# A change to a kernel

A Trainium2 kernel in raw Bass. Each change is traced through the code before it is run; then its result is given, and at the end why.

## The inputs

From the reference program:

~~~python
kernel_name = 'mk_adaln_d2_jaxref_r8_8c1278'
~~~

The reference program's inputs, by name, type and shape:

~~~text
L0_attn_x: float32 [8, 256, 128]
L0_attn_W_dkv: float32 [128, 32]
L0_attn_W_uk: float32 [32, 512]
L0_attn_W_uv: float32 [32, 512]
L0_attn_W_dq: float32 [128, 64]
L0_attn_W_uq: float32 [64, 512]
L0_attn_W_qr: float32 [64, 256]
L0_attn_W_kr: float32 [128, 32]
L0_attn_W_out: float32 [512, 128]
L0_attn_idx_wq: float32 [128, 256]
L0_attn_idx_wk: float32 [128, 64]
L0_attn_idx_w: float32 [4]
L0_attn_raw_delta: float32 [16]
L0_ffn_wqkv: float32 [2, 128, 1536]
L0_ffn_q_scale: float32 [2, 64]
L0_ffn_k_scale: float32 [2, 64]
L0_ffn_wo: float32 [2, 512, 128]
L0_ffn_ln_g: float32 [2, 128]
L0_ffn_ln_b: float32 [2, 128]
L0_ffn_w1: float32 [2, 128, 682]
L0_ffn_b1: float32 [2, 682]
L0_ffn_w2: float32 [2, 341, 128]
L0_ffn_b2: float32 [2, 128]
L0_c: float32 [8, 128]
L0_wmod: float32 [128, 768]
L1_attn_W_qkv: float32 [384, 128]
L1_attn_b_qkv: float32 [384]
L1_attn_W_out: float32 [128, 128]
L1_attn_b_out: float32 [128]
L1_ffn_gate_w: float32 [16, 128]
L1_ffn_expert_bias: float32 [16]
L1_ffn_w_gate: float32 [16, 128, 128]
L1_ffn_w_up: float32 [16, 128, 128]
L1_ffn_w_down: float32 [16, 128, 128]
L1_ffn_shared_gate_w: float32 [128, 128]
L1_ffn_shared_up_w: float32 [128, 128]
L1_ffn_shared_down_w: float32 [128, 128]
L1_c: float32 [8, 128]
L1_wmod: float32 [128, 768]
~~~

## The kernel

This version passes the check below. Parts that the changes do not touch are left out, as marked.

~~~python
import math
from contextlib import ExitStack
import numpy as np
import concourse.bass as bass
from concourse import mybir
F32 = mybir.dt.float32
BF16 = mybir.dt.bfloat16
U32 = mybir.dt.uint32
ALU = mybir.AluOpType
ACT = mybir.ActivationFunctionType
AX = mybir.AxisListType
P = 128
B, L, D = 8, 256, 128
NB = 2
PASSES = B // NB
NT = NB * L // P
W = NB * L
H, DH, DR, DC, DQ = 8, 64, 32, 32, 64
IH = 4
LW, RANKS = 64, 32
GT = L - LW
GP = 4
NG = GT // GP
GF = DC + 2 * DR
WIN = 64
HID = 341
SETUP = ("weights_loaded", "cols_set", "setup_exp", "c_act_ready", "delta_ready", "delta_sin", "mod_mm", "absorb_mm",
         "setup_done", "dve_setup_step", "act_setup_step")
ACROSS = ("x_loaded", "y_stored")
HC = [128, 128, 85]
E1, TOPK = 16, 8
H1, D1 = 16, 8
WMAX = 192
EXCLUDED, FORWARD, TAKEN = -3.0e38, -1.0e30, -3.4e38
MASKED = -1.0e30
SCALE_A = float(DH + DR) ** -0.5
SCALE_1 = 1.0 / math.sqrt(D1)
ROUTE = 2.826
LN_AND_EXP = "natural_log_exp_and_others"
LN_SHIFT = 65536.0
def shape_constants():
# ... lines 42 to 50 left out
    rank = np.arange(LW, LW + RANKS).astype(f)[None, :] * np.tile(theta, 2)[:, None]
# ... lines 52 to 81 left out
    c["pick"] = np.tile(np.eye(E1, dtype=f), (3, 1))
    c["source"] = (np.arange(P)[:, None] + np.array([[0, P]])).astype(f)
    return c
class Steps:
    def __init__(self, eng, sem):
        self.eng, self.sem, self.n = eng, sem, 0
    def mark(self, ins):
        ins.then_inc(self.sem, 1)
        self.n += 1
        return self.n
    def wait(self, n=None):
        self.eng.wait_ge(self.sem, self.n if n is None else n)
    def link(self, ins):
        self.mark(ins)
        self.wait()
def program(nc, A, out, idx_scratch, score_scratch):
    ctx = ExitStack()
    with ctx:
        def sb(name, shape, dt=F32):
            return ctx.enter_context(nc.sbuf_tensor(name, shape, dt))
        done = ctx.enter_context(nc.semaphore("pass_done"))
        go = {n: ctx.enter_context(nc.semaphore("go_" + n)) for n in ("sp", "act", "dve", "pe")}
        sems = {}
        def sig(name):
            if name not in sems:
                sems[name] = ctx.enter_context(nc.semaphore(name))
            return sems[name]
        SAf = sb("SAf", [P, 4096])
        loads = []
        def weight(name, shape, src=None):
            t = sb("w_" + name, shape)
            loads.append((t[tuple(slice(None) for _ in shape)], A[name] if src is None else src))
            return t
        ident = weight("ident", [P, P])
        rank_a = weight("rank_a", [GF, RANKS])
# ... lines 117 to 216 left out
        topi = sb("topi", [P, NT, RANKS], U32)
        topb = sb("topb", [P, NT, RANKS], BF16)
        kto = sb("kto", [P, 4096])
        irel = kto[:, 1024:4096].rearrange("p (k h n) -> p k h n", k=NT, h=IH)
        hot0 = kto[:, 0:3072].bitcast(BF16)
        oTa = kto[:, 3072:4096].rearrange("p (i n) -> p i n", i=2)
        kT = kto[:, 0:2048].rearrange("p (i n) -> p i n", i=4)
        k1T, q1T = kto[:, 0:W], kto[:, W:2 * W]
        q_own = kto[:, 2 * W:6 * W].rearrange("p (s h n) -> p s h n", s=4, h=4)
        oT = kto[:, 2048:4096].rearrange("p (i n) -> p i n", i=4)
        hot1 = big[:, 0:LW * RANKS // 2].bitcast(BF16)
        wide = sb("wide", [P, GT * RANKS])
        gath = wide[0:GF, :]
        idxb = [wide[:, 3072:6144].bitcast(BF16), SAf[:, 1024:4096].bitcast(BF16)]
        og = wide[0:DC, 0:GT * H].rearrange("p (t h) -> p t h", h=H)
        qiT = wide[:, 0:1024].rearrange("p (i n) -> p i n", i=2)
        kiT = wide[:, 1024:1536]
        vt = wide[:, 0:3072].rearrange("p (b c n) -> p b c n", b=NB, c=3)
        hh = wide[:, 3072:4608].rearrange("p (c n) -> p c n", c=3)
        qk_own = [big[:, 0:1024]] + [wide[:, c:c + 1024] for c in (3072, 4096, 5120)]
        v_own = wide[:, 0:NT * H1 * 32].rearrange("p (k g j n) -> p k g j n", k=NT, g=4, j=4)
        moe_g = wide[:, 2048:3072].rearrange("p (s n) -> p s n", s=2)
        moe_h = wide[:, 3072:4096].rearrange("p (s n) -> p s n", s=2)
        PT = sb("PT", [P, 4, 512])
        qk_part = [PT[:, 2 * s:2 * s + 2, :].rearrange("p u n -> p (u n)") for s in range(2)]
        mx = sb("mx", [P, 16, H])
        nb = sb("nb", [P, 16, H])
        ls = sb("ls", [P, 16, H])
        rl = sb("rl", [P, 16, H])
        ssq = sb("ssq", [P, NT, 2 * H])
        rs = sb("rs", [P, NT, 2 * H])
        cqs = sb("cqs", [P, NT, H])
        rt = sb("rt", [P, 8, NT * E1])
        rsm = sb("rsm", [P, 4 * NT + 8 * NT])
        combT = sb("combT", [E1, W])
        ps = ctx.enter_context(nc.psum_tensor("ps", [P, 8, 512], F32))
        def pass_end(eng, name):
            eng.drain().then_inc(done, 1)
            eng.wait_ge(go[name], 1)
            eng.sem_clear(go[name])
        def cols(k):
            return slice(P * k, P * k + P)
        def bcols(b):
            return slice(L * b, L * b + L)
        def keys(T):
            return P if T == 0 else WMAX
        def key_cols(b, T):
            return slice(L * b, L * b + P) if T == 0 else slice(L * b + LW, L * b + L)
        def SA(a, T, width):
            if a < 4 and a >= 2:
                first = GT * H + (a - 2) * H * (P + RANKS)
                flat = wide[:, first:first + H * width]
            else:
                flat = SAf[:, 2048 * T:2048 * T + H * width]
            return flat.rearrange("p (h n) -> p h n", h=H)
        def bc(ap, axis, n):
            v = ap.unsqueeze(axis)
            shape = list(v.shape)
            shape[axis] = n
            return v.broadcast_to(shape)
        q_tmp = [[PT[:, 2 * s + i // 2, 256 * (i % 2):256 * (i % 2) + 256] for i in range(4)] for s in range(2)]
        comb3 = big[:, 1536:1536 + NT * 3 * E1].rearrange("p (k s e) -> p k s e", k=NT, s=3)
        comb_part = big[:, 1792:1824].bitcast(BF16)
        comb_rem = big[:, 1856:1920]
        y_tok = PT[:, 3, :].rearrange("p (k n) -> p k n", k=NT)
        combS = PT[0:3 * E1, 0, 0:W // 2].bitcast(BF16)
        ls1, rl1 = (t[:, 0:8, :].rearrange("p u h -> p (u h)") for t in (ls, rl))
        def probs1(u):
            return SAf[:, 1024 * (u % 4):1024 * (u % 4) + 1024].rearrange("p (e n) -> p e n", e=4)
        def turned_copy1(eng, u, which, done_):
            z = 2 * u + which
            eng.wait_ge(sig("l1_turned"), z + 1)
            if u >= 2:
                eng.wait_ge(sig("l1_pv"), u - 1)
            if which == 0:
                ins = eng.activation(PT[:, z % 4, :], ps[:, 4 + z % 3, :], ACT.Copy)
            else:
                ins = eng.tensor_copy(PT[:, z % 4, :], ps[:, 4 + z % 3, :])
            ins.then_inc(sig(done_), 1)
        def turn_bank(a, u):
            return (4, 5, 4, 4)[u] if a < 4 else (4, 5, 6, 4)[u]
        UNITS = {0: [(0, 0), (4, 0)], 1: [(0, 0), (0, 1), (4, 0), (4, 1)]}
        UNITS_BEFORE = [0, 2, 6, 8]
        block = ctx.enter_context(nc.Block())
        @block.sync
        def _(sp):
            for dst, src in loads:
                sp.dma_start(dst, src).then_inc(sig("weights_loaded"), 16)
            for dst, src in rows:
                n = dst.shape[-1] if len(dst.shape) == 2 else dst.shape[1] * dst.shape[2]
                flat = dst[:, :] if len(dst.shape) == 2 else dst[:, :, :].rearrange("p a n -> p (a n)")
                sp.dma_start(flat, src.to_broadcast([P, n])).then_inc(sig("weights_loaded"), 16)
            src = A["x"][0:NB, :, :].rearrange("b (t p) d -> p (b t) d", p=P)
            sp.dma_start(x_tok[:, :, :], src).then_inc(sig("x_loaded"), 16)
            sp.sem_inc(sig("y_stored"), 16)
            with sp.Fori(0, PASSES) as it:
                sp.wait_ge(sig("x_turned"), 1)
                src = A["x"][bass.ds(NB * it + NB, NB), :, :].rearrange("b (t p) d -> p (b t) d", p=P)
                sp.dma_start(x_tok[:, :, :], src).then_inc(sig("x_loaded"), 16)
                for b in range(NB):
                    sp.wait_ge(sig("top_ready"), 2 * b + 2)
                    first = LW * RANKS
                    sp.dma_start(idx_scratch[b, 0:first].rearrange("(p r) -> p r", r=RANKS),
                                 topb[LW:P, 2 * b, :]).then_inc(sig(f"idx_saved{b}"), 16)
                    sp.dma_start(idx_scratch[b, first:].rearrange("(p r) -> p r", r=RANKS),
                                 topb[:, 2 * b + 1, :]).then_inc(sig(f"idx_saved{b}"), 16)
                    sp.wait_ge(sig(f"idx_saved{b}"), 32)
                    sp.dma_start(idxb[b], idx_scratch[b:b + 1, :].to_broadcast([P, GT * RANKS]))\
                      .then_inc(sig(f"idx_spread{b}"), 16)
                def save_scores(b):
                    for n in range(3):
                        sp.wait_ge(sig("gsc_ready"), 3 * b + n + 1)
                        to = score_scratch[b, n, :].rearrange("(m q c) -> q m c", q=4, c=512)
                        sp.dma_start(to, gsc[:, n, :]).then_inc(sig("gsc_saved"), 16)
                def scores_back(b, T):
                    sp.wait_ge(sig("gsc_saved"), 48 * (b + 1))
                    sp.wait_ge(sig("hot_ready"), 2 * NB)
                    if b > 0:
                        sp.wait_ge(sig("gathT_mm"), 3 * NB)
                    for n in ([0] if T == 0 else [1, 2]):
                        p0 = LW if n == 0 else LW * (n - 1)
                        for t in range(GP):
                            own = score_scratch[b, n, :].rearrange("(t h g u r) -> t u g h r", t=GP, h=H, g=16, u=GP)
                            sp.dma_start(SA(2 * b + T, T, keys(T) + RANKS)[p0 + t:p0 + LW:GP, :, keys(T):], own[t, t])\
                              .then_inc(sig(f"gsc_back_{b}_{T}"), 16)
                def probs_out(b, T):
                    sp.wait_ge(sig("att_prob"), 2 * (2 * b + T + 1))
                    if b > 0:
                        sp.wait_ge(sig("xg_turned"), b)
                    for n in ([0] if T == 0 else [1, 2]):
                        p0 = LW if n == 0 else LW * (n - 1)
                        for t in range(GP):
                            sp.dma_start(xg[:, n, RANKS * t:RANKS * t + RANKS],
                                         SA(2 * b + T, T, keys(T) + RANKS)[p0 + t:p0 + LW:GP, :, keys(T):])\
                              .then_inc(sig(f"xg_loaded{T}"), 16)
                save_scores(0)
                scores_back(0, 0)
                scores_back(0, 1)
                save_scores(1)
                scores_back(1, 0)
                scores_back(1, 1)
                for b in range(NB):
                    for T in range(2):
                        probs_out(b, T)
                sp.wait_ge(sig("a_out"), 2 * NB)
                for i in range(3):
                    sp.dma_start(experts[:, i, :, :], A["experts"][:, i, :, :]).then_inc(sig("experts_loaded"), 16)
                sp.wait_ge(sig("y_ready"), 1)
                dst = out[bass.ds(NB * it, NB), :, :].rearrange("b (t p) d -> p (b t) d", p=P)
                sp.dma_start(dst, y_tok[:, :, :]).then_inc(sig("y_stored"), 16)
                pass_end(sp, "sp")
            sp.wait_ge(sig("y_stored"), 16)
            sp.wait_ge(sig("x_loaded"), 16)
        @block.vector
        def _(dve):
            st = Steps(dve, sig("dve_setup_step"))
            dve.memset(mean_mat[:, :], 1.0 / P).then_inc(sig("cols_set"), 1)
            dve.memset(eps_col[:, :], 1e-5).then_inc(sig("cols_set"), 1)
            dve.memset(one_col[:, :], 1.0).then_inc(sig("cols_set"), 1)
            dve.memset(shift_col[:, :], 0.5 * math.log(LN_SHIFT)).then_inc(sig("cols_set"), 1)
            st.mark(dve.memset(sh[:, :, :], 0.0))
# ... lines 378 to 429 left out
            with dve.Fori(0, PASSES) as it:
                st = Steps(dve, sig("dve_step"))
                st.link(dve.tensor_copy(mod[:, :, :], modT[:, :, bass.ds(NB * it, NB)]))
                def layernorm(n, src, modulate):
                    for b in range(NB):
                        dve.wait_ge(sig("ln_mean"), 2 * n + b + 1)
                        dve.tensor_tensor(xc[:, bcols(b)], src[:, bcols(b)], ps[:, b, 0:L], ALU.subtract)\
                           .then_inc(sig("ln_centered"), 1)
                    dve.wait_ge(sig("ln_centered"), 2 * n + 2)
                    for b in range(NB):
                        dve.wait_ge(sig("ln_rstd"), 2 * n + b + 1)
                        st.link(dve.tensor_tensor(xc[:, bcols(b)], xc[:, bcols(b)], rstd[:, bcols(b)], ALU.mult))
                        modulate(b).then_inc(sig("ln_out"), 1)
                def by_batch(c, s, dst):
                    return lambda b: dve.tensor_scalar(dst[:, bcols(b)], xc[:, bcols(b)], mod[:, c, b:b + 1],
                                                       mod[:, s, b:b + 1], ALU.mult, ALU.add)
                def tile_scores(a, T, width, mask, factor, ready=None):
                    n, off = keys(T), P * T
                    for half in range(2):
                        for bank in (2 * half, 2 * half + 1):
                            dve.wait_ge(sig("att_mm"), 4 * a + bank + 1)
                            ins = dve.tensor_tensor(SA(a, T, width)[:, 2 * bank:2 * bank + 2, 0:n],
                                                    ps[:, bank, 0:2 * n].rearrange("p (h n) -> p h n", h=2),
                                                    bc(mask[:, off:off + n], 1, 2), ALU.add)
                            ins.then_inc(sig("att_evac"), 1)
                        if ready is not None and half == 0:
                            dve.wait_ge(*ready)
                        dve.wait_ge(sig("att_evac"), 4 * a + 2 * half + 2)
                        hs = slice(4 * half, 4 * half + 4)
                        st.link(dve.tensor_reduce(mx[:, a % 4, hs], SA(a, T, width)[:, hs, :], AX.X, ALU.max))
                        if factor is None:
                            ins = dve.tensor_scalar(nb[:, a % 4, hs], mx[:, a % 4, hs], -SCALE_A, None, ALU.mult)
                        else:
                            ins = dve.scalar_tensor_tensor(nb[:, a % 4, hs], mx[:, a % 4, hs], -1.0, factor[:, hs],
                                                           ALU.mult, ALU.mult)
                        ins.then_inc(sig("att_bias"), 1)
                def tile_norm(a, T, width):
                    for half in range(2):
                        hs = slice(4 * half, 4 * half + 4)
                        dve.wait_ge(sig("att_exp"), 2 * a + half + 1)
                        st.link(dve.reciprocal(rl[:, a % 4, hs], ls[:, a % 4, hs]))
                        v = SA(a, T, width)[:, hs, :]
                        dve.tensor_tensor(v, v, bc(rl[:, a % 4, hs], 2, width), ALU.mult).then_inc(sig("att_prob"), 1)
                def tile_pt(a, T):
                    for u in range(len(UNITS[T])):
                        if u % 2:
                            dve.wait_ge(sig("pt_mm"), 12 * (a // 4) + UNITS_BEFORE[a % 4] + u + 1)
                            rows_ = P if UNITS[T][u][1] == 0 else LW
                            dve.tensor_copy(PT[0:rows_, u, :], ps[0:rows_, turn_bank(a, u), :]).then_inc(sig("pt_dve"), 1)
                dve.wait_ge(sig("xT_copied"), 1)
                layernorm(0, xT[:, :], by_batch(1, 0, hT))
# ... lines 481 to 525 left out
                        dve.wait_ge(sig("kv_split"), 5)
                    dve.tensor_scalar(hot0[:, :], idxb[b], source[:, 0:1], None, ALU.is_equal).then_inc(sig("hot_ready"), 1)
                    dve.tensor_scalar(hot1[:, :], idxb[b][:, 2 * LW * RANKS:], source[:, 1:2], None, ALU.is_equal)\
                       .then_inc(sig("hot_ready"), 1)
                    dve.wait_ge(sig("hot_ready"), 2 * b + 2)
                    if b > 0:
                        dve.wait_ge(sig("gscore_mm"), 3 * b)
                        dve.wait_ge(sig("gathT_mm"), 3 * b)
                    for g in range(12):
                        dve.wait_ge(sig("gather_mm"), 12 * b + g + 1)
                        dve.tensor_tensor(gath[:, 512 * g:512 * g + 512].rearrange("p (t r) -> p t r", r=RANKS),
                                          ps[0:GF, 5 + g % 3, :].rearrange("p (t r) -> p t r", r=RANKS),
                                          bc(rank_tab[:, :], 1, 16), ALU.mult).then_inc(sig("gath_evac"), 1)
                for a in range(2 * NB + 2):
                    b, T = a // 2, a % 2
                    if a >= 2:
                        tile_pt(a - 2, T)
                    if a < 2 * NB:
                        if T == 0:
                            st.link(dve.memset(SA(a, 0, P + RANKS)[0:LW, :, P:], MASKED))
                        tile_scores(a, T, keys(T) + RANKS, mask_a, None,
                                    (sig(f"gsc_back_{b}_{T}"), 64 * (1 + T)))
                    if 0 < a <= 2 * NB:
                        tile_norm(a - 1, 1 - T, keys(1 - T) + RANKS)
                for b in range(NB):
                    dve.wait_ge(sig("a_out"), 2 * b + 2)
                    xb = xT[:, bcols(b)]
                    st.link(dve.scalar_tensor_tensor(xb, ps[:, 6, 0:L], mod[:, 2, b:b + 1], xb, ALU.mult, ALU.add))
                    xl = xT[:, L * b + LW:L * b + L]
                    dve.scalar_tensor_tensor(xl, ps[:, 6, L:L + GT], mod[:, 2, b:b + 1], xl, ALU.mult, ALU.add)\
                       .then_inc(sig("x_updated"), 1)
                def shift(n, b):
                    f = fT[:, bcols(b)]
                    dve.tensor_copy(sh[0:64, b, :], f[0:64]).then_inc(sig("shifted"), 1)
                    dve.tensor_copy(sh[64:P, b, 1:L], f[64:P, 0:L - 1]).then_inc(sig("shifted"), 1)
                    dve.wait_ge(sig("shifted"), 4 * n + 2 * b + 2)
                dve.wait_ge(sig("x_updated"), 2)
                layernorm(1, xT[:, :], by_batch(4, 3, fT))
                for b in range(NB):
                    dve.wait_ge(sig("ln_out"), 2 + b + 1)
                    shift(0, b)
                for l in range(2):
                    def turned_queries_keys(k):
                        T, m = k % 2, NT * l + k
                        dve.wait_ge(sig("qk_squared"), m + 1)
                        v3 = lambda ap: ap.rearrange("p (s h n) -> p s h n", s=2, h=H)
                        qk = ps[:, 2 * (k % 2):2 * (k % 2) + 2, :].rearrange("p s (h n) -> p s h n", h=H)
                        own = qk_own[k]
                        r0, r1 = v3(own), v3(qk_part[k % 2])
                        if k >= 2:
                            dve.wait_ge(sig("qk_added"), m - 1)
                        tab = xtab[:, l, T, :].rearrange("p (c s n) -> p c s n", c=2, s=2)
                        hd_ = DH // 2
                        dve.tensor_tensor(r0, qk, bc(tab[:, 0, :, :], 2, H), ALU.mult).then_inc(sig("qk_parts"), 1)
                        dve.tensor_tensor(r1[:, :, :, 0:hd_], qk[:, :, :, hd_:], bc(tab[:, 1, :, 0:hd_], 2, H), ALU.mult)\
                           .then_inc(sig("qk_parts"), 1)
                        dve.tensor_tensor(r1[:, :, :, hd_:], qk[:, :, :, 0:hd_], bc(tab[:, 1, :, hd_:], 2, H), ALU.mult)\
                           .then_inc(sig("qk_parts"), 1)
                        st.link(dve.tensor_reduce(ssq[:, k, :], SAf[:, 1024 * (k % 2):1024 * (k % 2) + 1024]
                                                  .rearrange("p (h n) -> p h n", n=DH), AX.X, ALU.add))
                        dve.tensor_scalar(ssq[:, k, :], ssq[:, k, :], 1e-24, None, ALU.max).then_inc(sig("ssq_ready"), 1)
                    def normed_keys(k):
                        m = NT * l + k
                        dve.wait_ge(sig("rs_ready"), m + 1)
                        nt = nb[:, 14:16, :].rearrange("p u h -> p (u h)")
                        st.link(dve.tensor_tensor(nt, ssq[:, k, :], rs[:, k, :], ALU.mult))
                        st.link(dve.scalar_tensor_tensor(nt, nt, -0.5, rs[:, k, :], ALU.mult, ALU.mult))
                        st.link(dve.scalar_tensor_tensor(rs[:, k, :], nt, 1.5, rs[:, k, :], ALU.add, ALU.mult))
                        st.mark(dve.tensor_scalar(cqs[:, k, :], rs[:, k, 0:H], 8.0, None, ALU.mult))
                        kk = qk_own[k][:, 512:1024].rearrange("p (h n) -> p h n", h=H)
                        dve.wait_ge(sig("qk_added"), m + 1)
                        dve.tensor_tensor(kk, kk, bc(rs[:, k, H:], 2, DH), ALU.mult).then_inc(sig("qk_ready"), 1)
                    turned_queries_keys(0)
                    for k in range(NT):
                        if k + 1 < NT:
                            turned_queries_keys(k + 1)
                        normed_keys(k)
                    for k in range(NT):
                        T, a = k % 2, 4 + 4 * l + k
                        if k >= 2:
                            dve.wait_ge(sig("pt_mm"), 12 * (l + 1) + UNITS_BEFORE[k - 1])
                        if k > 1:
                            tile_pt(a - 2, T)
                        tile_scores(a, T, keys(T), mask_w, cqs[:, k, :])
                        if k > 0:
                            tile_norm(a - 1, 1 - T, keys(1 - T))
                    tile_pt(a - 1, 1 - T)
                    tile_norm(a, T, keys(T))
                    tile_pt(a, T)
                    for b in range(NB):
                        dve.wait_ge(sig("f_o"), NB * l + b + 1)
                        st.link(dve.tensor_tensor(fT[:, bcols(b)], ps[:, b, 0:L], fT[:, bcols(b)], ALU.add))
                        shift(2 * l + 1, b)
                    def affine(b):
                        return dve.tensor_scalar(hT[:, bcols(b)], xc[:, bcols(b)], ln_gb[:, l, 0:1], ln_gb[:, l, 1:2],
                                                 ALU.mult, ALU.add)
                    layernorm(2 + l, sh[:, :, :].rearrange("p b t -> p (b t)"), affine)
                    for c in range(3):
                        dve.wait_ge(sig("f_a"), 3 * l + c + 1)
                        dve.wait_ge(sig("f_gelu"), 3 * l + c + 1)
                        m = HC[c]
                        dve.scalar_tensor_tensor(hh[0:m, c, :], ps[0:m, c, :], b1[0:m, l, 0, c:c + 1], PT[0:m, c, :],
                                                 ALU.add, ALU.mult).then_inc(sig("f_hidden"), 1)
                    for b in range(NB):
                        dve.wait_ge(sig("f_down"), NB * l + b + 1)
                        f = fT[:, bcols(b)]
                        dve.scalar_tensor_tensor(f, ps[:, 6 + b, 0:L], b2[:, l:l + 1], f, ALU.add, ALU.add)\
                           .then_inc(sig("f_done"), 1)
                        dve.wait_ge(sig("f_done"), NB * l + b + 1)
                        if l == 0:
                            shift(2, b)
                        else:
                            dve.scalar_tensor_tensor(xT[:, bcols(b)], f, mod[:, 5, b:b + 1], xT[:, bcols(b)],
                                                     ALU.mult, ALU.add).then_inc(sig("x_updated"), 1)
                dve.wait_ge(sig("x_updated"), 4)
                layernorm(4, xT[:, :], by_batch(7, 6, hT))
                dve.wait_ge(sig("qk1_mm"), 2)
                dve.tensor_scalar(k1T, ps[:, 1, :], b1k[:, 0:1], None, ALU.add).then_inc(sig("k1_copied"), 1)
                for u in range(4 * NT):
                    dve.wait_ge(sig("l1_mm"), u + 1)
                    b0 = 2 * (u % 2)
                    st.link(dve.tensor_reduce(mx[:, u, 0:4].rearrange("p (g j) -> p g j", j=2),
                                              ps[:, b0:b0 + 2, :].rearrange("p g (j n) -> p g j n", j=2), AX.X, ALU.max))
                    dve.tensor_scalar(nb[:, u, 0:4], mx[:, u, 0:4], -SCALE_1, None, ALU.mult).then_inc(sig("l1_bias"), 1)
                    if u > 0:
                        turned_copy1(dve, u - 1, 1, "l1_pt_dve")
                turned_copy1(dve, u, 1, "l1_pt_dve")
                dve.wait_ge(sig("l1_exp"), 4 * NT)
                dve.reciprocal(rl1, ls1).then_inc(sig("l1_recip"), 1)
                dve.wait_ge(sig("l1_recip_wide"), 1)
                dve.wait_ge(sig("l1_pv"), 4 * NT)
                dve.tensor_tensor(hT[:, :], ps[:, 7, :], xc, ALU.mult).then_inc(sig("att1_ready"), 1)
                dve.wait_ge(sig("l1_out"), 1)
                for b in range(NB):
                    st.link(dve.tensor_scalar(xc[:, bcols(b)], ps[:, 1, bcols(b)], b1out[:, 0:1], mod[:, 8, b:b + 1],
                                              ALU.add, ALU.mult))
                    dve.tensor_tensor(xT[:, bcols(b)], xT[:, bcols(b)], xc[:, bcols(b)], ALU.add).then_inc(sig("x_updated"), 1)
                dve.wait_ge(sig("x_updated"), 6)
                layernorm(5, xT[:, :], by_batch(10, 9, hT))
                v4 = lambda ap: ap.rearrange("p (k e) -> p k e", e=E1)
                den, sc, sel, rep, msk, wgt = (rt[:, i, :] for i in range(6))
                dve.wait_ge(sig("route_exp"), 1)
                st.link(dve.tensor_scalar(den, den, 1.0, None, ALU.add))
                st.link(dve.reciprocal(sc, den))
                st.link(dve.tensor_tensor(v4(sel), v4(sc), bc(e_bias[:, :], 1, NT), ALU.add))
                for k in range(NT):
                    st.mark(dve.max(rsm[:, 8 * k:8 * k + 8], v4(sel)[:, k, :]))
                st.wait()
                for k in range(NT):
                    st.mark(dve.match_replace(v4(rep)[:, k, :], rsm[:, 8 * k:8 * k + 8], v4(sel)[:, k, :], TAKEN))
                st.wait()
                st.link(dve.tensor_tensor(msk, rep, sel, ALU.not_equal))
                st.link(dve.tensor_tensor(wgt, msk, sc, ALU.mult))
                st.link(dve.tensor_reduce(rsm[:, 32:36], v4(wgt), AX.X, ALU.add))
                st.link(dve.reciprocal(rsm[:, 36:40], rsm[:, 32:36]))
                st.link(dve.scalar_tensor_tensor(v4(comb_rem), v4(wgt), ROUTE, bc(rsm[:, 36:40], 2, E1), ALU.mult, ALU.mult))
                for s in range(3):
                    st.link(dve.tensor_copy(comb_part, comb_rem))
                    ins = dve.tensor_copy(comb3[:, :, s, :], v4(comb_part))
                    if s < 2:
                        st.mark(ins)
                        st.link(dve.tensor_tensor(comb_rem, comb_rem, comb_part, ALU.subtract))
                ins.then_inc(sig("comb_ready"), 1)
# ... lines 689 to 706 left out
        def _(act):
# ... lines 708 to 718 left out
            with act.Fori(0, PASSES) as it:
# ... lines 720 to 723 left out
                def layernorm(n):
                    for b in range(NB):
                        act.wait_ge(sig("ln_centered"), 2 * n + b + 1)
                        act.activation(sq[:, bcols(b)], xc[:, bcols(b)], ACT.Square).then_inc(sig("ln_squared"), 1)
                    for b in range(NB):
                        r = rstd[:, bcols(b)]
                        act.wait_ge(sig("ln_var"), 2 * n + b + 1)
                        st.link(act.activation(r, ps[:, 2 + b, 0:L], ACT.Ln, bias=eps_col[:, :]))
                        act.activation(r, r, ACT.Exp, scale=-0.5).then_inc(sig("ln_rstd"), 1)
                def tile_exp(a, T, width, scale):
                    for h in range(H):
                        if h % 4 == 0:
                            act.wait_ge(sig("att_bias"), 2 * a + h // 4 + 1)
                        v = SA(a, T, width)[:, h, :]
                        ins = act.activation(v, v, ACT.Exp, bias=nb[:, a % 4, h:h + 1],
                                             scale=SCALE_A if scale is None else scale[:, h:h + 1],
                                             accum_out=ls[:, a % 4, h:h + 1])
                        if h % 4 == 3:
                            ins.then_inc(sig("att_exp"), 1)
                def tile_pt(a, T):
                    for u in range(0, len(UNITS[T]), 2):
                        act.wait_ge(sig("pt_mm"), 12 * (a // 4) + UNITS_BEFORE[a % 4] + u + 1)
                        act.activation(PT[:, u, :], ps[:, turn_bank(a, u), :], ACT.Copy)\
                           .then_inc(sig("pt_act"), 1)
                def tile_out(a, dst):
                    act.wait_ge(sig("att_pv"), a + 1)
                    n = dst.shape[1]
                    act.activation(dst[:, :, cols(a % 4)], ps[:, 7, 0:n * P].rearrange("p (i n) -> p i n", i=n), ACT.Copy)\
                       .then_inc(sig("o_copied"), 1)
# ... lines 753 to 772 left out
                def split_copy(i, src, n):
                    if n > 0:
                        act.wait_ge(sig("kv_split"), n)
                    act.activation(kv_part[i][:, :, :], src, ACT.Copy).then_inc(sig("kv_split"), 1)
# ... lines 777 to 836 left out
                for a in range(2 * NB + 2):
                    T = a % 2
# ... lines 839 to 842 left out
                    if 0 < a <= 2 * NB:
                        tile_pt(a - 1, 1 - T)
                    if a >= 3 and T == 1:
                        gathered((a - 3) // 2)
                layernorm(1)
                for l in range(2):
                    def values(b, c):
                        act.wait_ge(sig("v_mm"), 6 * l + 3 * b + c + 1)
                        r = LW if c == 2 else P
                        act.activation(vt[0:r, b, c, :], ps[0:r, 4 + c % 2, :], ACT.Copy).then_inc(sig("v_copied"), 1)
                    def squares(k):
                        m = NT * l + k
                        act.wait_ge(sig("qk_mm"), m + 1)
                        if k >= 2:
                            act.wait_ge(sig("ssq_ready"), m - 1)
                        act.activation(SAf[:, 1024 * (k % 2):1024 * (k % 2) + 1024]
                                       .rearrange("p (s n) -> p s n", s=2),
                                       ps[:, 2 * (k % 2):2 * (k % 2) + 2, :], ACT.Square).then_inc(sig("qk_squared"), 1)
# ... lines 861 to 881 left out
                    for k in range(NT):
# ... lines 883 to 886 left out
                        if k > 0:
                            tile_pt(a - 1, 1 - T)
                    tile_out(a - 1, oT)
                    tile_pt(a, T)
                    tile_out(a, oT)
                    layernorm(2 + l)
# ... lines 893 to 906 left out
                        act.activation(v_own[:, k, :, j, D1 * j:D1 * j + D1], src[:, k, :, j, :], ACT.Copy)\
                           .then_inc(sig("v1_copied"), 1)
                for u in range(4 * NT):
                    act.wait_ge(sig("l1_bias"), u + 1)
                    if u >= 4:
                        act.wait_ge(sig("l1_turned"), 2 * u - 6)
                    for e in range(4):
                        ins = act.activation(probs1(u)[:, e, :], ps[:, 2 * (u % 2) + e // 2, L * (e % 2):L * (e % 2) + L],
                                             ACT.Exp, bias=nb[:, u, e:e + 1], scale=SCALE_1,
                                             accum_out=ls1[:, H1 * (u // 4) + 4 * e + u % 4:H1 * (u // 4) + 4 * e + u % 4 + 1])
                    ins.then_inc(sig("l1_exp"), 1)
                    if u > 0:
                        turned_copy1(act, u - 1, 0, "l1_pt_act")
                turned_copy1(act, u, 0, "l1_pt_act")
                act.wait_ge(sig("l1_recip_turned"), 1)
                act.activation(combT[:, :], ps[0:H1, 0, :], ACT.Copy).then_inc(sig("l1_recip_copied"), 1)
                act.wait_ge(sig("l1_recip_mm"), 1)
                act.activation(xc, ps[:, 1, :], ACT.Copy).then_inc(sig("l1_recip_wide"), 1)
                layernorm(5)
                act.wait_ge(sig("route_mm"), 1)
                act.activation(rt[:, 0, :], ps[:, 7, 0:NT * E1], ACT.Exp, scale=-1.0).then_inc(sig("route_exp"), 1)
                act.wait_ge(sig("comb_turned"), 1)
                act.activation(combS, ps[0:3 * E1, 7, :], ACT.Copy).then_inc(sig("comb_copied"), 1)
                for e in range(E1 + 1):
                    act.wait_ge(sig("e_gate"), e + 1)
                    if e >= 2:
                        act.wait_ge(sig("e_hidden"), e - 1)
                    act.activation(moe_g[:, e % 2, :], ps[:, e % 2, :], ACT.Silu).then_inc(sig("e_silu"), 1)
                act.wait_ge(sig("y_turned"), 1)
                act.activation(y_tok[:, :, :], ps[:, 7, :].rearrange("p (k n) -> p k n", k=NT), ACT.Copy).then_inc(sig("y_ready"), 1)
                pass_end(act, "act")
        @block.tensor
        def _(pe):
            mm = pe.matmul
            pe.wait_ge(sig("weights_loaded"), 16 * (len(loads) + len(rows)))
            for h in range(H):
                last = mm(ps[0:DQ, 1, DC * h:DC * h + DC], uqT[:, h, :], ukT[:, h, :], start=True, stop=True)
            last.then_inc(sig("absorb_mm"), 1)
            for h in range(H):
                last = mm(ps[0:DC, 2 + h // 4, D * (h % 4):D * (h % 4) + D], uvT[:, h, :], w_out0[:, h, :],
                          start=True, stop=True)
            last.then_inc(sig("absorb_mm"), 1)
            for h in range(H):
                q = DC * (h % 4)
                last = mm(ps[q:q + DC, 4, D * (h // 4):D * (h // 4) + D], uvT[:, h, :], w_out0[:, h, :],
                          start=True, stop=True)
            last.then_inc(sig("absorb_mm"), 1)
            mm(ps[:, 5, 0:1], w1o[:, :], b1v[:, :], start=True, stop=True).then_inc(sig("absorb_mm"), 1)
            pe.wait_ge(sig("c_act_ready"), 1)
            for j in range(12):
                last = mm(ps[:, 0, B * j:B * j + B], wmod[:, j // 6, D * (j % 6):D * (j % 6) + D], c_act[:, j // 6, :],
                          start=True, stop=True)
            last.then_inc(sig("mod_mm"), 1)
            pe.wait_ge(sig("setup_done"), 1)
            with pe.Fori(0, PASSES) as it:
                pe.wait_ge(sig("x_loaded"), 16)
                pe.sem_clear(sig("x_loaded"))
                for k in range(NT):
                    last = pe.transpose(ps[:, 0, cols(k)], x_tok[:, k, :], ident[:, :])
                last.then_inc(sig("x_turned"), 1)
                def layernorm(n, src, source=None, before=0, each=1):
                    for b in range(NB):
                        if source is not None:
                            pe.wait_ge(sig(source), before + each * (b + 1))
                        mm(ps[:, b, 0:L], mean_mat[:, :], src[:, bcols(b)], start=True, stop=True).then_inc(sig("ln_mean"), 1)
                    for b in range(NB):
                        pe.wait_ge(sig("ln_squared"), 2 * n + b + 1)
                        mm(ps[:, 2 + b, 0:L], mean_mat[:, :], sq[:, bcols(b)], start=True, stop=True).then_inc(sig("ln_var"), 1)
                    pe.wait_ge(sig("ln_out"), 2 * n + 2)
                def tile_scores(a, T, queries_of, keys_of):
                    k, n = a % 4, keys(T)
                    for h in range(H):
                        last = mm(ps[:, h // 2, n * (h % 2):n * (h % 2) + n], queries_of(h, cols(k)),
                                  keys_of(h, key_cols(k // 2, T)), start=True, stop=True)
                        if h % 2:
                            last.then_inc(sig("att_mm"), 1)
                def tile_pt(a, T, width):
                    for u, (h0, c) in enumerate(UNITS[T]):
                        first, n = (0, P) if c == 0 else (P, LW)
                        pe.wait_ge(sig("att_prob"), 2 * a + h0 // 4 + 1)
                        if u == 3 or (u == 2 and a < 4):
                            pe.wait_ge(sig("pt_act"), pt_act(a) + (2 if u == 3 and a < 4 else 1))
                        for i in range(4):
                            last = pe.transpose(ps[0:n, turn_bank(a, u), P * i:P * i + P],
                                                SA(a, T, width)[:, h0 + i, first:first + n], ident[:, :])
                        last.then_inc(sig("pt_mm"), 1)
                def pt_act(a):
                    return 6 * (a // 4) + UNITS_BEFORE[a % 4] // 2
                def tile_pv(a, T, m, lhs):
                    per = P // m
                    chunks = 1 + T
                    if a > 0:
                        pe.wait_ge(sig("o_copied"), a)
                    for h0 in range(0, H, per):
                        for c in range(chunks):
                            u = (h0 // 4) * chunks + c
                            who = "pt_act" if u % 2 == 0 else "pt_dve"
                            if h0 % 4 == 0:
                                pe.wait_ge(sig(who), pt_act(a) + u // 2 + 1)
                            n = P if c == 0 else LW
                            for h in range(h0, h0 + per):
                                q = m * (h % per)
                                last = mm(ps[q:q + m, 7, P * (h // per):P * (h // per) + P], lhs(h, c),
                                          PT[0:n, u, P * (h % 4):P * (h % 4) + P], start=(c == 0), stop=(c == chunks - 1))
                    last.then_inc(sig("att_pv"), 1)
                pe.wait_ge(sig("xT_copied"), 1)
                layernorm(0, xT[:, :])
                for w, bank, r in ((w_ki[:, :], 3, P), (w_qi[:, 0:P], 4, P), (w_qi[:, P:], 5, P), (w_dq[:, :], 2, DQ)):
                    mm(ps[0:r, bank, :], w, hT[:, :], start=True, stop=True).then_inc(sig("a_proj"), 1)
                n = DC + DR
                for k in range(NT):
                    mm(ps[:, 6, n * k:n * k + n], hT[:, cols(k)], w_kv[:, :], start=True, stop=True)
                for b in range(NB):
                    mm(ps[:, 6, n * NT + DC * b:n * NT + DC * b + DC], hT[:, L * b + LW:L * b + LW + P], w_kv[:, 0:DC],
                       start=True, stop=True)
                for b in range(NB):
                    c0 = n * NT + DC * NB + DC * b
                    last = mm(ps[0:LW, 6, c0:c0 + DC], hT[:, L * b + L - LW:L * b + L], w_kv[:, 0:DC], start=True, stop=True)
                last.then_inc(sig("kv_proj"), 1)
                pe.wait_ge(sig("a_copied"), 4)
                for k in range(NT):
                    b, T = k // 2, k % 2
                    n = LW if T == 0 else WMAX
                    if k >= 2:
                        pe.wait_ge(sig("irel"), 2 * k - 2)
                    for h in (0, 2, 1, 3):
                        r = slice(DH * (h % 2), DH * (h % 2) + DH)
                        last = mm(ps[:, 2 + 2 * (k % 2) + h % 2, n * (h // 2):n * (h // 2) + n], qiT[r, h // 2, cols(k)],
                                  kiT[r, L * b:L * b + n], start=True, stop=True)
                    last.then_inc(sig("iscore_mm"), 1)
                pe.wait_ge(sig("ka_ready"), 2)
                for k in range(NT):
                    last = pe.transpose(ps[:, 7, cols(k)], ka[:, k, :, :].rearrange("p s n -> p (s n)"), ident[:, :])
                last.then_inc(sig("kaT_turned"), 1)
                pe.wait_ge(sig("irel"), 2 * NT)
                def queries_raw(k):
                    if k >= 2:
                        pe.wait_ge(sig("q2_log"), 2 * k - 2)
                        pe.wait_ge(sig("q_latent"), 2 * k - 2)
                    mm(ps[:, k % 2, :], cqT[:, cols(k)], w_q2[:, :], start=True, stop=True).then_inc(sig("q2_mm"), 1)
                def gather(b):
                    pe.wait_ge(sig("hot_ready"), 2 * b + 2)
                    for g in range(12):
                        if 12 * b + g >= 3:
                            pe.wait_ge(sig("gath_evac"), 12 * b + g - 2)
                        terms = [(kv_part[i][:, 2 * b, :], hot0[:, 512 * g:512 * g + 512]) for i in range(3)]
                        if g >= 8:
                            terms += [(kv_part[i][:, 2 * b + 1, :], hot1[:, 512 * (g - 8):512 * (g - 8) + 512])
                                      for i in range(3)]
                        for i, (l_, r_) in enumerate(terms):
                            last = mm(ps[0:GF, 5 + g % 3, :], l_, r_, start=(i == 0), stop=(i == len(terms) - 1))
                        last.then_inc(sig("gather_mm"), 1)
                queries_raw(0)
                for k in range(NT):
                    if k == NT - 1:
                        pe.wait_ge(sig("kv_split"), 5)
                        pe.wait_ge(sig("ka_copied"), 2)
                        gather(0)
                    if k + 1 < NT:
                        queries_raw(k + 1)
                    if k > 0:
                        pe.wait_ge(sig("qa_copied"), k)
# ... lines 1069 to 1130 left out
                for a in range(2 * NB + 2):
                    T = a % 2
# ... lines 1133 to 1140 left out
                    if 0 < a <= 2 * NB:
                        if a > 1:
                            pe.wait_ge(sig("pt_act"), pt_act(a - 1))
                            pe.wait_ge(sig("pt_dve"), pt_act(a - 1))
                        tile_pt(a - 1, 1 - T, keys(1 - T) + RANKS)
                    if a >= 3 and T == 1:
                        gathered((a - 3) // 2)
                layernorm(1, xT[:, :], "x_updated", 0)
                for l in range(2):
                    def values(b, c):
                        n = 6 * l + 3 * b + c
                        if n > 0:
                            pe.wait_ge(sig("v_copied"), n)
                        pe.wait_ge(sig("shifted"), 8 * l + 2 * b + 2)
                        first, m = ((0, P), (LW, P), (L - LW, LW))[c]
                        mm(ps[0:m, 4 + c % 2, :], sh[:, b, first:first + m], wqkv[:, l, 1024:], start=True, stop=True)\
                          .then_inc(sig("v_mm"), 1)
                    def queries_keys(k):
                        m = NT * l + k
                        if k >= 2:
                            pe.wait_ge(sig("qk_parts"), 3 * (m - 1))
                            pe.wait_ge(sig("qk_squared"), m - 1)
                        pe.wait_ge(sig("shifted"), 8 * l + 2 * (k // 2) + 2)
                        x = sh[:, k // 2, P * (k % 2):P * (k % 2) + P]
                        bank = 2 * (k % 2)
                        mm(ps[:, bank, :], x, wqkv[:, l, 0:512], start=True, stop=True)
                        mm(ps[:, bank + 1, :], x, wqkv[:, l, 512:1024], start=True, stop=True).then_inc(sig("qk_mm"), 1)
# ... lines 1168 to 1189 left out
                    def values0(a, T):
                        b = (a % 4) // 2
                        tile_pv(a, T, DH, lambda h, c: vt[0:(P if c == 0 else LW), b, T + c, DH * h:DH * h + DH])
                    for k in range(NT + 2):
# ... lines 1194 to 1200 left out
                        if 0 < k <= NT:
                            pe.wait_ge(sig("pt_act"), pt_act(a - 1))
                            pe.wait_ge(sig("pt_dve"), pt_act(a - 1))
                            tile_pt(a - 1, 1 - T, keys(1 - T))
                    a = 4 + 4 * l + NT - 1
                    pe.wait_ge(sig("o_copied"), a + 1)
# ... lines 1207 to 1228 left out
                def scores1(u):
                    k = u // 4
                    pe.wait_ge(sig("q_own"), u + 1)
                    if u >= 2:
                        pe.wait_ge(sig("l1_exp"), u - 1)
                    for e in range(4):
                        last = mm(ps[:, 2 * (u % 2) + e // 2, L * (e % 2):L * (e % 2) + L], q_own[:, u % 4, e, :],
                                  k1T[:, bcols(k // 2)], start=True, stop=True)
                    last.then_inc(sig("l1_mm"), 1)
                def turn1(u):
                    pe.wait_ge(sig("l1_exp"), u + 1)
                    for z in (2 * u, 2 * u + 1):
                        if z >= 3:
                            pe.wait_ge(sig("l1_pt_act" if (z - 3) % 2 == 0 else "l1_pt_dve"), (z - 3) // 2 + 1)
                        for i in range(4):
                            e, c = 2 * (z % 2) + i // 2, i % 2
                            last = pe.transpose(ps[:, 4 + z % 3, P * i:P * i + P], probs1(u)[:, e, P * c:P * c + P], ident[:, :])
                        last.then_inc(sig("l1_turned"), 1)
                def values1(u):
                    k, g = u // 4, u % 4
                    pe.wait_ge(sig("l1_pt_act"), u + 1)
                    pe.wait_ge(sig("l1_pt_dve"), u + 1)
                    for c in range(2):
                        for e in range(4):
                            z, i = 2 * u + e // 2, 2 * (e % 2) + c
                            last = mm(ps[32 * e:32 * e + 32, 7, cols(k)], v_own[:, 2 * (k // 2) + c, e, g, :],
                                      PT[:, z % 4, P * i:P * i + P], start=(g == 0 and c == 0), stop=(g == 3 and c == 1))
                    last.then_inc(sig("l1_pv"), 1)
                pe.wait_ge(sig("k1_copied"), 1)
# ... lines 1258 to 1277 left out
                def expert_in(e):
                    s = e % 2
                    if e >= 2:
                        pe.wait_ge(sig("e_silu"), e - 1)
                    mm(ps[:, s, :], experts[:, 0, e, :], hT[:, :], start=True, stop=True).then_inc(sig("e_gate"), 1)
                    if e >= 2:
                        pe.wait_ge(sig("e_hidden"), e - 1)
                    mm(ps[:, 2 + s, :], experts[:, 1, e, :], hT[:, :], start=True, stop=True).then_inc(sig("e_up"), 1)
                def expert_weight(e):
                    if e < E1:
                        mm(ps[:, 4 + e % 2, :], bc(pick_bf[:, e], 1, P), combS, start=True, stop=True)\
                          .then_inc(sig("e_comb"), 1)
# ... lines 1290 to 1312 left out
        def _(pool):
            pool.wait_ge(sig("setup_done"), 1)
            with pool.Fori(0, PASSES) as it:
# ... lines 1316 to 1321 left out
                for k in range(NT):
                    T = k % 2
# ... lines 1324 to 1366 left out
                for i, number in enumerate(numbers):
                    if i + 1 == len(numbers) or numbers[i + 1] != number + 1:
                        pool.sem_clear(range(numbers[first], number + 1))
                        first = i + 1
                for name in sorted(go):
                    pool.sem_inc(go[name], 1)
def lay_out(a):
# ... lines 1374 to 1390 left out
    o["delta_col"] = np.tile(n["L0_attn_raw_delta"], GF // (DR // 2)).reshape(GF, 1)
# ... lines 1392 to 1418 left out
    o["experts"] = np.stack(both, 0).transpose(3, 0, 1, 2)
    return {k: np.ascontiguousarray(v) for k, v in o.items()}
def kernel(**inputs):
    import concourse.bacc as bacc
# ... lines 1423 to 1425 left out
    A = {k: nc.dram_tensor("in_" + k, v.shape, mybir.dt.from_np(v.dtype), kind="ExternalInput").ap()
         for k, v in arrays.items()}
    out = nc.dram_tensor("out_x", (B, L, D), F32, kind="ExternalOutput").ap()
    idx = nc.dram_tensor("idx_scratch", (NB, GT * RANKS), BF16, kind="Internal").ap()
    scores = nc.dram_tensor("score_scratch", (NB, 3, P * 512), F32, kind="Internal").ap()
    program(nc, A, out, idx, scores)
    r = run_bass_kernel_spmd(nc, [{"in_" + k: v for k, v in arrays.items()}], core_ids=[0])
    return r.results[0]["out_x"]
~~~

## The check

Each version is built for the chip and then run in the instruction-level simulator with its race detector on. The run must end, and the outputs must be finite and agree with the reference within bounds. A version can fail by a data race, a semaphore race, a deadlock, NaN or inf, wrong values, a read of memory that it has not written, or a refusal by the build. The simulator fills memory that was never written with NaN and refuses most reads of bytes that still belong to an earlier tile. The race detector takes semaphore waits and drains, with what follows from them, as order. Queue order serves between TensorE's matmuls and transposes, except in the row-tile case below; on another engine it does not order a compute instruction's write after an earlier compute instruction's read, whatever the distance. It also counts as data races, when nothing orders them, two engines on one PSUM bank and 32-partition quadrant, reads included; two matmuls from different row tiles of one tiling mode into one bank and quadrant; and two Pool instructions in which different Q7 cores both read or both write the same 16 partitions, the cores being counted from each operand's start partition. A wait on an engine's compute instruction covers its earlier compute instructions. Most reads of SBUF or PSUM bytes last written under another tensor's name are refused, padding included.

## Change 1, to the kernel above

~~~diff
--- before.py
+++ after.py
@@ -294,7 +294,7 @@
                 ins = eng.tensor_copy(PT[:, z % 4, :], ps[:, 4 + z % 3, :])
             ins.then_inc(sig(done_), 1)
         def turn_bank(a, u):
-            return (4, 5, 4, 4)[u] if a < 4 else (4, 5, 6, 4)[u]
+            return (4, 5, 4, 5)[u] if a < 4 else (4, 5, 6, 5)[u]
         UNITS = {0: [(0, 0), (4, 0)], 1: [(0, 0), (0, 1), (4, 0), (4, 1)]}
         UNITS_BEFORE = [0, 2, 6, 8]
         block = ctx.enter_context(nc.Block())
@@ -984,8 +984,10 @@
                     for u, (h0, c) in enumerate(UNITS[T]):
                         first, n = (0, P) if c == 0 else (P, LW)
                         pe.wait_ge(sig("att_prob"), 2 * a + h0 // 4 + 1)
-                        if u == 3 or (u == 2 and a < 4):
-                            pe.wait_ge(sig("pt_act"), pt_act(a) + (2 if u == 3 and a < 4 else 1))
+                        if u == 2 and a < 4:
+                            pe.wait_ge(sig("pt_act"), pt_act(a) + 1)
+                        if u == 3:
+                            pe.wait_ge(sig("pt_dve"), pt_act(a) + 1)
                         for i in range(4):
                             last = pe.transpose(ps[0:n, turn_bank(a, u), P * i:P * i + P],
                                                 SA(a, T, width)[:, h0 + i, first:first + n], ident[:, :])
~~~

### Trace

1. The diff, hunk by hunk.
   - `turn_bank`: unit 3 moves from PSUM bank 4 to bank 5 for all tiles `a`. Units 0 to 2 keep banks 4, 5, 4 for `a < 4` and 4, 5, 6 otherwise.
   - PE `tile_pt`: unit 2 (`a < 4`) still waits for `pt_act` at `pt_act(a) + 1`. Unit 3 now waits for `pt_dve` at `pt_act(a) + 1`, where it waited for `pt_act`.

2. Bank hand-over. Unit 3 overwrites bank 5, which unit 1 filled. Its reader is DVE: `if u % 2:` then `dve.tensor_copy(PT[0:rows_, u, :], ps[0:rows_, turn_bank(a, u), :]).then_inc(sig("pt_dve"), 1)`. Both readers use the same `turn_bank`, so the bank follows the change.
   Is the count right? Odd units per tile are 1, 2, 1, 2, a total of 6 per four tiles. `6 * (a // 4) + UNITS_BEFORE[a % 4] // 2` gives 0, 1, 3, 4 for tiles 0 to 3, the DVE copies before each tile. Adding 1 names unit 1 of this tile. For `a = 1` the wait is for 2: tile 0's copy and tile 1's unit 1. The value is exact, and bank 5 is free when it is met.

3. Unit 0 of the following tile enters bank 4 and unit 1 enters bank 5. The loops place `pe.wait_ge(sig("pt_act"), pt_act(a - 1))` and the same for `pt_dve` ahead of `tile_pt(a - 1, ...)`. Those cover every copy of earlier tiles, unit 3 in bank 5 included, so this order holds.

4. The new wait makes PE depend on DVE in the middle of a tile. Does DVE reach unit 1's copy without needing unit 3? In the first attention loop, DVE iteration `a` runs `tile_pt(a - 2, T)`, `tile_scores(a, ...)`, `tile_norm(a - 1, ...)`.
   For tile 1, norms come in iteration 2. Iteration 3 opens with `tile_pt(1, 1)`, whose unit 1 waits for `pt_mm >= 0 + 2 + 1 + 1 = 4`. PE has raised 2 for tile 0 and 2 for units 0 and 1, so the copy runs, `pt_dve` becomes 2, and PE does unit 3. DVE then waits for 6 for unit 3 and gets it.
   Tile 3 goes the same way in iteration 5: `pt_mm >= 8 + 2 = 10`, then `pt_dve = 5`, which PE wants as 4 + 1. No cycle arises here.

5. `gathered` is left out, so its PSUM banks beside unit 3 of tile 3 cannot be judged; nothing is concluded about them.

6. The windowed loop, `l = 0`, `a = 4 + k`. DVE has an additional wait ahead of its copies:
   `if k >= 2: dve.wait_ge(sig("pt_mm"), 12 * (l + 1) + UNITS_BEFORE[k - 1])`, followed by `if k > 1: tile_pt(a - 2, T)`.
   - `k = 0` and `k = 1`: no `tile_pt`; scores of tiles 4 and 5, norm of tile 4.
   - `k = 2`: the wait is for 12 + 2 = 14, meaning tile 4's two units are turned. PE can supply these, because tile 4 has no unit 3. `tile_pt(4, 0)` copies unit 1, and `pt_dve` goes from 6 to 7. Scores of tile 6 and the norm of tile 5 follow.
   - `k = 3`: the wait is for 12 + `UNITS_BEFORE[2]` = 18, meaning all four units of tile 5 are turned. Only after it comes `tile_pt(5, 1)`.

7. PE on tile 5 (`a % 4 = 1`): `att_prob` is raised by DVE's norm at `k = 2`. Units 0, 1 and 2 go to banks 4, 5, 6 with no further `tile_pt` waits, and `pt_mm` reaches 14 + 3 = 17. Unit 3 then waits for `pt_dve >= pt_act(5) + 1`, where `pt_act(5) = 6 + 2 // 2 = 7`, so for 8.
   Can something else lift `pt_dve` from 7 to 8? The only printed increment is DVE's `tile_pt`, and copy number 8 is unit 1 of tile 5, behind DVE's wait for 18. Can `pt_mm` reach 18 otherwise? Its increments come from PE's `tile_pt`, which is stopped at 17.
   PE needs 8 and DVE holds 7; DVE needs 18 and PE holds 17. The cycle is closed and no schedule avoids it. Before the change, unit 3 waited for ACT's copy of unit 0, and ACT's `tile_pt` waits only for the unit being copied, so `pt_mm` could reach 18.

8. ACT continues through units 0 and 2 of tile 5, then waits for `att_pv` or later increments that PE never makes. SP and Pool cannot help. Operand shapes and engines are unaltered: a DVE read of bank 5 in fp32 is legal.

9. Weighing: the bank reuse itself is ordered, and the first loop runs through. The mutual wait of `pt_mm >= 18` and `pt_dve >= 8` in the first pass is certain on every schedule. A conflict in the unseen `gathered` is only unknown. The forecast is a run that stops in the windowed attention's second tile, a deadlock.

Verdict before the run: it deadlocks (chance of passing: 3 in 100).

### Result

The version deadlocked.

~~~text
DeadlockException: Deadlock detected!
simulate(): machine quiescent with 54 timeline(s) still parked — deadlock:
  core 0 I-1837: parked on SemWait { wait: SyncWait { sync_type: semaphore, id: 155, ant_name: Some("att_bias"), wait_mode: sem_ge_imm, wait_value: Some(15), wait_reg: None }, receive_overhead_ns: 8 }
  core 0 I-3216: parked on SemWait { wait: SyncWait { sync_type: semaphore, id: 158, ant_name: Some("pt_dve"), wait_mode: sem_ge_imm, wait_value: Some(8), wait_reg: None }, receive_overhead_ns: 29 }
[cut]
~~~

## Trying a fix

Step 7 found this cycle. The `pt_dve` 8 wait is PE's for unit 3 of tile 5; `att_bias` 15 is ACT's for tile 7. The list is cut before DVE. The `pt_mm` 18 wait must guard only the score overwrite of tile 7, after `tile_pt`.

~~~diff
--- before.py
+++ after.py
@@ -603,8 +603,7 @@
                     for k in range(NT):
                         T, a = k % 2, 4 + 4 * l + k
-                        if k >= 2:
-                            dve.wait_ge(sig("pt_mm"), 12 * (l + 1) + UNITS_BEFORE[k - 1])
                         if k > 1:
                             tile_pt(a - 2, T)
+                            dve.wait_ge(sig("pt_mm"), 12 * (l + 1) + UNITS_BEFORE[k - 1])
                         tile_scores(a, T, keys(T), mask_w, cqs[:, k, :])
                         if k > 0:
~~~

DVE copies unit 1 of tile 5 at `pt_mm` 16, which raises `pt_dve` to 8 and frees PE's unit 3. The wait for 18 still precedes `tile_scores`, so `SAf` stays protected. The earlier copy into `PT` needs tile 4's `tile_pv` ahead of tile 5's transposes, a likely order. Any use of bank 5 by the left-out `gathered` is the remaining, smaller risk. Chance of passing: 91 in 100.

The patched version passed the check.

The run confirms that the cycle is gone and that no checked conflict follows in the left-out `gathered` or around `tile_pv`, whose order the forecast guessed from lines not shown; the patched version was not run on a chip. It cures the fault and keeps the whole change. Only DVE's early wait moves. It adds no order: `tile_pt` already ends on a wait for the same `pt_mm` count, 14 or 18 at `l = 0` and 26 or 30 at `l = 1`, so the moved wait is redundant.

## Why change 1 failed

The rule comes from the code: PE and DVE may not each wait for a count that only the other can raise, when each would raise it behind its own wait. Before the change, unit 3 waited on `pt_act`, and ACT's copy of unit 0 of tile 5 needs `pt_mm` only at 15. That let PE finish the tile while DVE still stood at its early wait. A chip would hang on the changed version too.

The trace in hindsight. Step 7 decided it, and the runs bear it out. Recounted, the values in steps 2, 4 and 6 hold, among them 14 and 18 for the DVE waits.

Step 8 is false where it says ACT "then waits for `att_pv` or later increments that PE never makes". The message shows a wait on `att_bias` at 15. In the printed code only ACT makes that wait, in `tile_exp` of tile 7, and DVE raises the count. That step guessed at ACT's order, whose lines in the `k` loop are left out.

Step 5 rested on left-out lines. The patched version leaves the bank change in place and passes, so no checked conflict followed there.

To carry over. When a change makes a producer wait for a consumer's copy in the middle of a tile, check in every loop that calls it whether the consumer first waits for that producer's whole tile before making the copy.
